# A change to a kernel

A Trainium2 kernel in raw Bass for eight cores. Each change is traced through the code before it is run; then its result is given, and at the end why.

## The inputs

From the reference program:

~~~python
kernel_name = 'mk_decoder_postln_d2_seqx_r8_97d042'
~~~

The reference program's inputs, by name, type and shape, before any split over the cores:

~~~text
x: float32 [32, 100, 256]
ctx_512: float32 [32, 1444, 64]
L0_attn_Wq: float32 [256, 256]
L0_attn_bq: float32 [256]
L0_attn_Wk: float32 [256, 256]
L0_attn_bk: float32 [256]
L0_attn_Wv: float32 [256, 256]
L0_attn_bv: float32 [256]
L0_attn_Wo: float32 [256, 256]
L0_attn_bo: float32 [256]
L0_xattn_Wq: float32 [256, 256]
L0_xattn_Wkv_expand: float32 [512, 64]
L0_xattn_Wout: float32 [256, 256]
L0_ffn_W1: float32 [1024, 256]
L0_ffn_W2: float32 [256, 1024]
L1_attn_w_norm: float32 [256]
L1_attn_w_qkv: float32 [384, 256]
L1_attn_w_out: float32 [256, 256]
L1_xattn_Wq: float32 [2048, 256]
L1_xattn_w_kc_q: float32 [16, 128, 192]
L1_xattn_w_kc_kv: float32 [16, 128, 64]
L1_xattn_W_qr: float32 [16, 192, 64]
L1_xattn_W_kr: float32 [16, 64, 64]
L1_xattn_Wo: float32 [256, 2048]
L1_ffn_w_gate: float32 [1024, 256]
L1_ffn_w_up: float32 [1024, 256]
L1_ffn_w_down: float32 [256, 1024]
~~~

## The kernel

This version passes the check below. Parts that the changes do not touch are left out, as marked.

~~~python
from contextlib import ExitStack
import numpy as np
import concourse.bass as bass
from concourse import mybir
F32 = mybir.dt.float32
F16 = mybir.dt.float16
BF16 = mybir.dt.bfloat16
ALU = mybir.AluOpType
ACT = mybir.ActivationFunctionType
AX = mybir.AxisListType
P = 128
CORES = 8
BY_BATCH = ("x", "ctx_512")
SLOTS = 4
HALF = SLOTS // 2
D = 256
DC = D // P
FF = 1024
FC = FF // P
LAT = 64
H0, HD0 = 16, 16
H1, KV1, HD1 = 32, 8, 8
HX, KX, QX, RX = 16, 128, 192, 64
QH = QX // 2
NKEY = 1444
NCH = 12
KP = -(-NKEY // NCH)
LASTK = NKEY - (KP - 1) * NCH
EPS = 1e-5
MAGIC = 12582912.0
QMAX, QMIN = 32767.0, -32768.0
ACT_SCALE = 0.1
PART1 = 4 * HD1
NEG = -1.0e30
HPB = 4
VROWS = P // HPB
SUM_ROW = HD0
NPIECE = 3
UH = 4
UNITS = HX // UH
PAIRS = NCH // 2
CPIECE = NCH // NPIECE
FRONT = (["xT0", "qk0", "v0", "kv_x0", "out_a0", "ln1", "xT1", "q_x0"]
# ... lines 44 to 48 left out
LAG = 1
LONG_LAG = 3
GROW = "hid_a"
SHRINK = "quant_xT"
STARTS = [t for t, stage in enumerate(FRONT) if not isinstance(stage, tuple) or stage[2] == "turn" or stage[1:] == (0, "scores")]
GROUPS = [FRONT[lo:hi] for lo, hi in zip(STARTS, STARTS[1:] + [len(FRONT)])]
def group_of(stage):
    return next(g for g, group in enumerate(GROUPS) if stage in group)
def lag_of(g):
    grown = max(0, g - group_of(GROW) + 1)
    shrunk = max(0, g - group_of(SHRINK) + 1)
    return max(LAG, min(LONG_LAG, LAG + grown) - shrunk)
def front_order():
    taken = 0
    for g in range(len(GROUPS)):
        for stage in GROUPS[g]:
            for j in range(HALF):
                yield stage, j
        while taken < g + 1 - lag_of(g):
            for stage in GROUPS[taken]:
                for j in range(HALF, SLOTS):
                    yield stage, j
            taken += 1
LATE = [stage for group in GROUPS[len(GROUPS) - LAG:] for stage in group]
def chunk_keys(c):
    return KP if c < LASTK else KP - 1
def chunk_at(c):
    return c * KP if c < LASTK else LASTK * KP + (c - LASTK) * (KP - 1)
def shape_constants(T):
    ident = np.eye(P, dtype=np.float32)
    causal = np.where(np.tril(np.ones((T, T), bool)), 0.0, NEG).astype(np.float32)
    def heads_of_rows(width):
        return (np.arange(P)[:, None] // width == np.arange(P // width)[None, :]).astype(np.float32)
    def picked(hd):
        picks = np.zeros((P, HPB, hd + 1), np.float32)
        for h in range(HPB):
            for d in range(hd):
                picks[h * VROWS + d, h, d] = 1.0
            picks[h * VROWS + SUM_ROW, h, hd] = 1.0
        return picks
# ... lines 89 to 91 left out
    cos1 = np.tile(np.concatenate([c, c], 1), (1, H1 + KV1)).astype(np.float32)
    sin1 = np.tile(np.concatenate([-s, s], 1), (1, H1 + KV1)).astype(np.float32)
# ... lines 94 to 101 left out
def decoder_kernel(nc, a):
    B, T, _ = a["x"].shape
    assert B == SLOTS and T <= P and HPB * T <= 512
    UQ = UH * T
    HU = UQ // 2
    with ExitStack() as ctx:
        def sb(name, shape, dt=F32):
            return ctx.enter_context(nc.sbuf_tensor(name, shape, dt))
        sems = {}
        def sem(name):
            if name not in sems:
                sems[name] = ctx.enter_context(nc.semaphore(name))
            return sems[name]
        ident = sb("ident_sb", [P, P])
        ident_b = sb("ident_b", [P, P], BF16)
        ident_h = sb("ident_h", [P, P], F16)
        ident_m = sb("ident_m", [P, P], F16)
        ones = sb("ones", [P, P])
# ... lines 120 to 142 left out
        NQKV = (H1 + 2 * KV1) * HD1
# ... lines 144 to 149 left out
        def per_slot(name, shape, dt=F32):
            return [sb(f"{name}{j}", shape, dt) for j in range(SLOTS)]
# ... lines 152 to 167 left out
        score_room = sb("scores", [P, SLOTS, HPB * T])
        scores = [score_room[0:T, j].rearrange("t (h k) -> t h k", h=HPB) for j in range(SLOTS)]
# ... lines 170 to 187 left out
        normed = attn
# ... lines 189 to 197 left out
        q_odd = [sb(f"q_odd{i}", [P, HU], F16) for i in range(2)]
        pmax = sb("pmax", [T, UH, NPIECE])
        umax = sb("umax", [T, UH], F16)
        prob_ring = sb("prob_ring", [P, 4, 2, UQ])
# ... lines 202 to 214 left out
        def part(rows, *shape):
            n = int(np.prod(shape))
            at = used[0]
            used[0] += n
            views = [r[0:rows, at:at + n] for r in room]
            if len(shape) == 2:
                views = [w.rearrange("p (a b) -> p a b", a=shape[0]) for w in views]
            return views
# ... lines 223 to 229 left out
        qrkr = part(QH, 2, LAT)
        cqk = part(KX, LAT)
        psum = ctx.enter_context(nc.psum_tensor("psum", [P, 8, 512], F32))
        SCORE = (0, 1)
        ACC = 2
        WORK = (3, 4, 5, 6, 7)
        LATE_BANKS = (5, 6, 7)
        front_bank = [psum[:, b, :] for b in (0, 5, 6, 7)]
        PVC = HPB * T
        def group_keys(j):
            return rot[j][:, H1 * HD1:].rearrange("t (g d) -> t g d", g=KV1).unsqueeze(2)\
                .broadcast_to([T, KV1, H1 // KV1, HD1])
# ... lines 242 to 256 left out
        ROTATE_AT = [FRONT[FRONT.index(first) + n] for first in (("x0", H0 // HPB - 1, "turn"), ("a1", 0, "turn"))
                     for n in range(4)]
        ROTATE_STEPS = range(6, 30, 3)
        ROUND_AT = "hid_b"
        PREP_FROM = "ln3"
        PREP_TO = "out_a1"
        PREP_SLOTS = (1, 3)
        prep_points = [(stage, j) for stage, j in front_order() if j in PREP_SLOTS
                       and FRONT.index(PREP_FROM) <= FRONT.index(stage) < FRONT.index(PREP_TO)]
        PREPARE = {prep_points[n * len(prep_points) // (3 * HX)]: n for n in range(3 * HX)}
        assert len(PREPARE) == 3 * HX
        def half_sem(name, j):
            return sem(f"{name}_{'ab'[j // HALF]}")
        def need(eng, name, j, r=0, R=1):
            eng.wait_ge(sem(name), j * R + r + 1)
        step_count = {"vector_step": 0, "pool_step": 0}
        def after_step(eng, name):
            step_count[name] += 1
            eng.wait_ge(sem(name), step_count[name])
        def need_round(eng, name, j, r, R):
            eng.wait_ge(half_sem(name, j), r * HALF + j % HALF + 1)
        EARLY_KEYS = {(("a1", 2 * n, "values"), SLOTS - 1): n for n in range(NPIECE)}
        EARLY_BANKS = (2, 4)
        def early_bank(n):
            return psum[:, EARLY_BANKS[n % len(EARLY_BANKS)], :]
        NORMS = ("ln1", "ln2", "ln3", "ln4")
        XNORMS = ("ln5", "final")
        def need_nth(eng, name, j, tag, tags):
            if tags is XNORMS:
                eng.wait_ge(sem(name), norm_order.index((tag, j, 0)) + 1)
            else:
                eng.wait_ge(half_sem(name, j), tags.index(tag) * HALF + j % HALF + 1)
        def norm_sem(name, j):
            return sem(name) if name.startswith("xnorm") else half_sem(name, j)
        NU = SLOTS * UNITS
        NPAIR = NU * PAIRS
        SUM_OPS = PAIRS
        def added(g):
            U, p = divmod(g, PAIRS)
            return U * SUM_OPS + max(p, 1)
        EARLY_HEADS = HX // 2 // UNITS * (UNITS - 1)
        MAX_AT = (0, 4, 6, 8, 10, UH * NPIECE, UH * NPIECE)
        def maxima_of(U, lo, hi):
            return [("max", U, k) for k in range(lo, hi)]
        FFN = [("gate", 0), ("up", 0), ("gate", 1), ("up", 1)]
        def between(U, p):
            uses = []
            j, u = divmod(U, UNITS)
            if p == 1 and U >= 1:
                uses.append([("sums", U - 1, 0)])
            if U + 1 < NU:
                uses += [maxima_of(U + 1, k, k + 2) for k in range(MAX_AT[p], MAX_AT[p + 1], 2)]
            if p == 3 and u == 0 and j > 0:
                uses.append([("out", j - 1, 0)])
            if u == 1 and j > 0 and p == 0:
                uses.append([("flip", j - 1, 0)])
            if u == 1 and 0 < j < SLOTS - 1 and 0 < p <= len(FFN):
                uses.append([(FFN[p - 1][0], j - 1, FFN[p - 1][1])])
            if u == 2 and 0 < j < SLOTS - 1 and p == 1:
                uses.append([("down", j - 1, 0)])
            if u == UNITS - 2 and 1 <= p <= NPIECE and 0 < j < SLOTS - 1:
                uses.append([("keys", j + 1, p - 1)])
            if p == 0 and u == UNITS - 2 and j + 1 < SLOTS:
                uses.append([("turn", j + 1, 0)])
            return uses
        def unit_items(g):
            U, p = divmod(g, PAIRS)
            j, u = divmod(U, UNITS)
            uses = between(U, p)
            chunks = [("chunk", n, 0) for n in (2 * g + 2, 2 * g + 3) if n < NU * NCH]
            late = [("out_begin", j, 0)] if g == NPAIR - 2 else []
            if g in ROTATE_STEPS:
                late.append(("rotate", 0, HALF * 4 + ROTATE_STEPS.index(g)))
            everything = [use for group in uses for use in group]
            if p == 0:
                items = chunks + [("pair", g, 0)] + everything + late
            elif p < PAIRS - 1:
                first, second, rest = uses[0] if uses else [], uses[1] if len(uses) > 1 else [], \
                    [use for group in uses[2:] for use in group]
                items = chunks[:1] + first + chunks[1:] + second + [("pair", g, 0)] + rest + late
            else:
                items = [("row", U + 1, 0)] if U + 1 < NU else []
                items += [("pair", g, 0), ("context", U, 0)] + chunks + everything
                items += [("query", U + 2, 0)] if U + 2 < NU else []
                items += late
            if j > 0 and (u, p) in NORM_AT and (j < SLOTS - 1 or u == 0):
                items.append((NORM_AT[u, p], j - 1, 0))
            return items
        NORM_AT = {(0, 3): "ln5", (0, 4): "ln5_end", (2, 1): "final", (2, 3): "final_end"}
        def opening():
            late = [("front", j, stage) for stage in LATE for j in range(HALF, SLOTS)]
            ends = [("front_end", j, 0) for j in range(SLOTS)]
            return ends[:1] + [("turn", 0, 0), ("ones", 1, 0)] + late + [("query", 0, 0)] + ends[1:] \
                + maxima_of(0, 0, UH * NPIECE) + [("row", 0, 0), ("query", 1, 0)] \
                + [("keys", 1, n) for n in range(NPIECE)] + [("chunk", 0, 0), ("chunk", 1, 0)]
        def tail():
            i, j = SLOTS - 2, SLOTS - 1
            return [("sums", NU - 1, 0), ("gate", i, 0), ("up", i, 0), ("out", j, 0), ("ln5", j, 0), ("gate", i, 1),
                    ("up", i, 1), ("ln5_end", j, 0), ("flip", j, 0), ("down", i, 0), ("gate", j, 0), ("final", i, 0),
                    ("up", j, 0), ("final_end", i, 0), ("gate", j, 1), ("up", j, 1), ("down", j, 0), ("final", j, 0),
                    ("final_end", j, 0)]
        ITEMS = opening() + [x for g in range(NPAIR) for x in unit_items(g)] + tail()
        norm_order = [item for item in ITEMS if item[0] in XNORMS]
        USES = ("keys", "query", "max", "row", "sums", "out", "flip", "gate", "up", "down", "turn")
        numbers = {x: n for n, x in enumerate(x for x in ITEMS if x[0] in USES and x[:2] != ("turn", 0))}
        switch = ITEMS.index(("front_end", SLOTS - 1, 0))
        before, last_in, bank_of = {}, {}, {}
        held = None
        for at, item in enumerate(ITEMS):
            if item in numbers and item not in bank_of or item[0] == "out_begin":
                free = [b for b in WORK if b != held and (at > switch or b not in LATE_BANKS)]
                b = min(free, key=lambda b: (last_in.get(b, -1), b))
                if item[0] == "out_begin":
                    item, held = ("out",) + item[1:], b
                before[item], bank_of[item], last_in[b] = last_in.get(b), b, numbers[item]
            elif item in bank_of:
                held = None
        def work_bank(item):
            return psum[:, bank_of[item], :]
        @block.sync
        def _(sp):
# ... lines 378 to 380 left out
            def load(pairs, name):
                for dst, src in pairs:
                    sp.dma_start(dst[:], src).then_inc(sem(name), 16)
# ... lines 384 to 387 left out
            def load_head(h):
                i = h % 2
                if h >= 2:
                    sp.wait_ge(sem("head_weights_used"), h - 1)
                for dst, src in ((w128_h[i], a["head_w128"][h]), (w96_h[i], a["head_w96"][h]), (w64_h[i], a["head_w64"][h])):
                    sp.dma_start(dst, src).then_inc(sem(f"head_weights{i}"), 16)
# ... lines 394 to 405 left out
                load_head(h)
            for j in (HALF - 1, SLOTS - 1):
                need(sp, "out_f0", j)
            for dst, src in late_loads:
                sp.dma_start(dst, src).then_inc(sem("late_weights"), 16)
            for j in range(SLOTS):
                need(sp, "final", j)
                sp.dma_start(a["out"][j], y[j][:]).then_inc(sem("stored"), 16)
            sp.wait_ge(sem("stored"), 16 * B)
        @block.tensor
        def _(pe):
            def mm(out, lhsT, rhs, start=True, stop=True):
                return nc.tensor.matmul(out, lhsT, rhs, start=start, stop=stop)
            pe.wait_ge(sem("constants_set"), 1)
            pe.wait_ge(sem("x_in"), 48)
            def prepare_head(n):
                h, third = divmod(n, 3)
                i = h % 2
                at = h % 2 * LAT
                if third == 0:
                    pe.wait_ge(sem(f"head_weights{i}"), 16 * 3 * (h // 2 + 1))
                    if h >= 1:
                        pe.wait_ge(sem("head_stored"), h)
                    for c in range(2):
                        last = mm(psum[0:QH, 1, c * LAT:(c + 1) * LAT], qrT_h[i][:, c * QH:(c + 1) * QH], krT_h[i])
                    last.then_inc(sem("qrkr"), 1)
                elif third == 1:
                    mm(psum[at:at + LAT, 3, 0:D], kckv_h[i], woT_h[i])
                    pe.wait_ge(sem("qrkr_sb"), h + 1)
                    for c in range(2):
                        last = mm(psum[0:KX, 1, 2 * LAT:3 * LAT], kcqT_h[i][:, c, :], qrkr[i][:, c, :], c == 0, c == 1)
                    last.then_inc(sem("cqk"), 1)
                else:
                    pe.wait_ge(sem("cqk_sb"), h + 1)
                    for c in range(DC):
                        last = mm(psum[:, 3, D + c * LAT:D + (c + 1) * LAT], wq_h[i][:, c * P:(c + 1) * P], cqk[i])
                    last.then_inc(sem("head_weights_used"), 1)
            def flip(out, src, dtype=F32):
                for c in range(DC):
                    last = nc.tensor.transpose(out[:, c * T:(c + 1) * T], src[:, c * P:(c + 1) * P],
                                               (ident if dtype == F32 else ident_b)[0:T, 0:T])
                return last
            def project(out, lhsT, rhs, chunks):
                for c in range(chunks):
                    last = mm(out, lhsT[:, c, :], rhs[:, c, :], c == 0, c == chunks - 1)
                return last
            def feature_major(out, w, src, cols):
                for n, m in enumerate(cols):
                    for c in range(DC):
                        last = mm(out[:, n * T:(n + 1) * T], w[:, c, m * P:(m + 1) * P], src[:, c, :],
                                  c == 0, c == DC - 1)
                return last
            def attention_round(j, stage):
                tag, r, half = stage
                heads, groups, hd, picks = (H0, H0, HD0, picks0) if tag == "x0" else (H1, KV1, HD1, picks1)
                R = heads // HPB
                bank = front_bank[j]
                if half == "scores":
                    if r == 0:
                        need(pe, "x0_qT" if tag == "x0" else "kT1_sb", j)
# ... lines 466 to 468 left out
                    need_round(pe, tag + "_kblock", j, r, R)
                    mm(bank[0:T, 0:HPB * T], ident_b[0:T, 0:T], mask[:], True, False)
                    if tag == "x0":
                        last = mm(bank[0:T, 0:HPB * T], qT[j][:, r // (P // HD0 // HPB), :],
                                  kblock[j][:, r % 2, :, :], False, True)
                    else:
                        last = mm(bank[0:T, 0:HPB * T], qpartsT[j][:, r, :], kblock1[j][:, r % 2, :, :], False, True)
                    last.then_inc(half_sem(tag + "_scores", j), 1)
                elif half == "values":
# ... lines 478 to 480 left out
                    for h in range(HPB):
                        last = mm(bank[h * VROWS:(h + 1) * VROWS, PVC:PVC + T], vaug[j][:, (r * HPB + h) * groups // heads, :],
                                  probsT[j][:, h, :])
                    last.then_inc(half_sem(tag + "_values", j), 1)
                else:
                    if half == "turn":
                        need_round(pe, tag + "_shifted", j, r, R)
                        for h in range(HPB):
                            last = nc.tensor.transpose(bank[0:T, h * T:(h + 1) * T], scores[j][:, h, :],
                                                       ident[0:T, 0:T])
                    if r > 0:
                        need_round(pe, tag + "_outT", j, r - 1, R)
                        last = mm(bank[0:T, PVC:PVC + HPB * (hd + 1)], outT[j], picks[:].rearrange("p h d -> p (h d)"))
                    last.then_inc(half_sem(tag + "_turned", j), 1)
            def front(j, stage):
# ... lines 496 to 498 left out
                elif stage == "xT0":
                    mm(bank[0:LAT, DC * T:(DC + 1) * T], ctx_head[:, j, :], ident[0:T, 0:T])
                    flip(bank, xf[j]).then_inc(sem("xT0"), 1)
                elif stage == "qk0":
# ... lines 503 to 509 left out
                elif stage == "kv_x0":
                    need(pe, "phi_v", j, 1, 2)
                    pe.wait_ge(sem("x0_weights"), 16 * len(x0_loads))
                    for m in range(DC):
                        mm(bank[:, m * T:(m + 1) * T], w_x0kv[:, m * P:(m + 1) * P], ctx_headT[j][:])
                    mm(bank[0:T, DC * T:DC * T + D], ctx_headT[j][:], w_x0kv[:, D:2 * D]).then_inc(sem("kv_x0"), 1)
                elif stage == "out_a0":
                    need(pe, "context0", j)
# ... lines 518 to 546 left out
                elif stage == "out_f0":
                    need(pe, "gelu", j)
                    project(bank[0:T, 0:D], hid[j], w_f0b, FC).then_inc(sem("out_f0"), 1)
                elif stage == "quant_xT":
                    need(pe, "quant_x", j)
                    flip(bank.bitcast(BF16), quant[j], BF16).then_inc(sem("quant_xT"), 1)
                elif stage == "qkv1":
                    need(pe, "quant_xT_sb", j)
                    project(bank[0:T, 0:NQKV], quantT[j], w_qkv_i, DC).then_inc(sem("qkv1"), 1)
                elif stage in ("qT1", "kT1"):
                    need(pe, "low1", j)
                    if stage == "kT1":
                        need(pe, "qT1_sb", j)
                    src = (qparts if stage == "qT1" else kparts)[j][:].rearrange("t h s d -> t (h s d)")
                    for r in range(H1 // HPB):
                        last = nc.tensor.transpose(bank.bitcast(F16)[:, r * T:(r + 1) * T],
                                                   src[:, r * P:(r + 1) * P], ident_h[0:T, 0:T])
                    last.then_inc(sem(stage), 1)
                elif stage == "quant_oT":
                    need(pe, "quant_o", j)
                    flip(bank.bitcast(BF16), quant[j], BF16).then_inc(sem("quant_oT"), 1)
                elif stage == "out_a1":
                    need(pe, "quant_oT_sb", j)
                    project(bank[0:T, 0:D], quantT[j], w_out_i, DC).then_inc(sem("out_a1"), 1)
            def project_heads(out, j, first, end):
                pe.wait_ge(sem("unit_out"), j * UNITS + end * UNITS // (HX // 2))
                for h in range(first, end):
                    last = mm(out[0:T, 0:D], ctxn[h // UH][:, h % UH * T:(h % UH + 1) * T], out_w[:, h, :],
                              h == 0, h == HX // 2 - 1)
                return last
            def turn_keys(out, j, k):
                for c in range(k * CPIECE, (k + 1) * CPIECE):
                    K, at = chunk_keys(c), chunk_at(c) - chunk_at(k * CPIECE)
                    last = nc.tensor.transpose(out[0:LAT, at:at + K], key[j][0:K, c, :], ident[0:K, 0:K])
                return last
            def early_keys(k):
                need(pe, "keys_rotated", 0)
                if k >= len(EARLY_BANKS):
                    pe.wait_ge(sem("early_low"), k - len(EARLY_BANKS) + 1)
                turn_keys(early_bank(k), 0, k).then_inc(sem("early_keys"), 1)
            def take(item):
                if before[item] is not None:
                    pe.wait_ge(sem("work_free"), before[item] + 1)
                elif bank_of[item] in LATE_BANKS:
                    need(pe, "ln4", SLOTS - 1)
                return work_bank(item)
            def score_chunk(n):
                U, c = divmod(n, NCH)
                j = U // UNITS
                if c == 0:
                    need(pe, "key_ones", j)
                    pe.wait_ge(sem("row_copied"), (U + 1))
                if n >= len(SCORE):
                    pe.wait_ge(sem("chunk_exp"), n - len(SCORE) + 1)
                K, at = chunk_keys(c), chunk_at(c)
                out = psum[0:K, SCORE[n % len(SCORE)], 0:UQ]
                mm(out, keyT_hi[j][:, at:at + K], q_hl[U % 2][:], True, False)
                mm(out, keyT_lo[j][:, at:at + K], q_hm[U % 2][:], False, True).then_inc(sem("chunk_scores"), 1)
            def value_pair(g):
                U, p = divmod(g, PAIRS)
                pe.wait_ge(sem("chunk_exp"), (2 * g + 2))
                if p == 0 and U >= 1:
                    pe.wait_ge(sem("context_copied"), U)
                for s in range(2):
                    c = 2 * p + s
                    K = chunk_keys(c)
                    for half in range(2):
                        last = mm(psum[half * LAT:(half + 1) * LAT, ACC, 0:HU], key[U // UNITS][0:K, c, :],
                                  prob[g % 4][0:K, s, half * HU:(half + 1) * HU], c == 0, c == NCH - 1)
                last.then_inc(sem("pairs_used"), 1)
            def walk(items):
                for item in items:
                    what, i, k = item
                    if item == ("out", SLOTS - 1, 0):
                        out = work_bank(item)
                    elif item in numbers:
                        out = take(item)
                    if what == "front":
                        front(i, k)
                    elif what == "out_begin":
                        project_heads(take(("out", i, 0)), i, 0, EARLY_HEADS)
                    elif what == "chunk":
                        score_chunk(i)
                    elif what == "pair":
                        value_pair(i)
                    elif what == "turn":
                        need(pe, "ln4", i)
                        if i == 0:
                            flip(front_bank[0], x[i]).then_inc(sem("xT4"), 1)
                        else:
                            flip(out, x[i]).then_inc(sem("work_ready"), 1)
                    elif what == "keys":
                        need(pe, "keys_rotated", i)
                        turn_keys(out, i, k).then_inc(sem("work_ready"), 1)
                    elif what == "query":
                        j, u = divmod(i, UNITS)
                        if u < 2:
                            need(pe, "xT4_sb", j)
                        for pair in range(UH // 2):
                            h = u * UH + 2 * pair
                            for c in range(DC):
                                last = mm(out[:, pair * T:(pair + 1) * T],
                                          score_w[:, c, h:h + 2, :].rearrange("p h l -> p (h l)"),
                                          xTx[j][:, c, :], c == 0, c == DC - 1)
                        last.then_inc(sem("work_ready"), 1)
                    elif what == "max":
                        j = i // UNITS
                        if k == 0:
                            pe.wait_ge(sem("q_high"), (i + 1))
                        pair, piece, odd = k // 2 // NPIECE, k // 2 % NPIECE, k % 2
                        lo, hi = chunk_at(piece * CPIECE), chunk_at((piece + 1) * CPIECE)
                        rows = slice(odd * LAT, (odd + 1) * LAT)
                        q = (q_odd if odd else q_hm)[i % 2][rows, pair * T:(pair + 1) * T]
                        mm(out[0:T, 0:hi - lo], q, keyT_hi[j][rows, lo:hi]).then_inc(sem("work_ready"), 1)
                    elif what == "row":
                        pe.wait_ge(sem("umax"), (i + 1))
                        for h in range(UH):
                            last = mm(out[LAT:LAT + 1, h * T:(h + 1) * T], umax[:, h:h + 1], ident_m[0:T, 0:T])
                        last.then_inc(sem("work_ready"), 1)
                    elif what == "sums":
                        if i < NU - 1:
                            pe.wait_ge(sem("prob_sum"), (i + 1) * SUM_OPS)
                            parts = [ptotal]
                        else:
                            pe.wait_ge(sem("prob_sum"), i * SUM_OPS + PAIRS - 2)
                            pe.wait_ge(sem("chunk_exp"), 2 * NPAIR)
                            parts = [psums[:, 0], psums[:, 1], prob[(NPAIR - 1) % 4][:, 0], prob[(NPAIR - 1) % 4][:, 1]]
                        for n, part_of in enumerate(parts):
                            K = KP if n < 2 else chunk_keys(NCH - 1)
                            for half in range(2):
                                last = mm(out[half * LAT:(half + 1) * LAT, 0:HU], ones[0:K, 0:LAT],
                                          part_of[0:K, half * HU:(half + 1) * HU], n == 0, n == len(parts) - 1)
                        last.then_inc(sem("work_ready"), 1)
# ... lines 680 to 686 left out
                        pe.wait_ge(sem("late_weights"), 16 * len(late_loads))
                        feature_major(out, w_f1g if what == "gate" else w_f1u, xTf, range(k * HPB, (k + 1) * HPB))\
                            .then_inc(sem("work_ready"), 1)
                    elif what == "down":
                        for c in range(FC):
                            if c % HPB == 0:
                                pe.wait_ge(sem("work_free"), numbers[("up", i, c // HPB)] + 1)
                            last = mm(out[0:T, 0:D], fhid[:, c // HPB, c % HPB * T:(c % HPB + 1) * T], w_f1d[:, c, :],
                                      c == 0, c == FC - 1)
                        last.then_inc(sem("work_ready"), 1)
            for stage, j in front_order():
                if (stage, j) == (ROUND_AT, 0):
                    pe.wait_ge(sem("wabs"), 1)
                    mm(psum[:, 3, 0:2], ones[:], wstat[:, 0:2]).then_inc(sem("wabs_sum"), 1)
                front(j, stage)
                if (stage, j) in PREPARE:
                    prepare_head(PREPARE[stage, j])
                if (stage, j) in EARLY_KEYS:
                    early_keys(EARLY_KEYS[stage, j])
            pe.wait_ge(sem("head_stored"), HX)
            walk(ITEMS)
        @block.scalar
        def _(act):
            def run(out, in_, func=ACT.Copy, **kw):
                return nc.scalar.activation(out, in_, func, **kw)
            def measure_weights():
                act.wait_ge(sem("a1_weights"), 16 * len(a1_loads))
                run(wtmp, w_qkv[:], ACT.Abs, accum_out=wstat[:, 0:1]).then_inc(sem("wabs_qkv"), 1)
                act.wait_ge(sem("wabs_qkv"), 1)
                run(wtmp[:, :, 0:D], w_out[:], ACT.Abs, accum_out=wstat[:, 1:2]).then_inc(sem("wabs"), 1)
            def prepare_head(n):
                h, third = divmod(n, 3)
                i = h % 2
                at = h % 2 * LAT
                if third == 0:
                    act.wait_ge(sem("qrkr"), h + 1)
                    run(qrkr[i].rearrange("p c d -> p (c d)"), psum[0:QH, 1, 0:2 * LAT]).then_inc(sem("qrkr_sb"), 1)
                elif third == 1:
                    act.wait_ge(sem("cqk"), h + 1)
                    run(cqk[i], psum[:, 1, 2 * LAT:3 * LAT]).then_inc(sem("cqk_sb"), 1)
                else:
                    if h == 0:
                        act.wait_ge(sem("wround"), 6)
                    act.wait_ge(sem("head_weights_used"), h + 1)
                    run(out_w[at:at + LAT, h // UH * 2 + h % UH // 2, :], psum[at:at + LAT, 3, 0:D])
                    run(score_w[:, :, h, :], psum[:, 3, D:D + DC * LAT].rearrange("p (c d) -> p c d", c=DC))\
                        .then_inc(sem("head_stored"), 1)
            def two(src):
                return src[:, 0:DC * T].rearrange("p (c t) -> p c t", c=DC)
            def front(j, stage):
                bank = front_bank[j]
                if isinstance(stage, tuple):
                    tag, r, half = stage
                    R, hd = (H0 // HPB, HD0) if tag == "x0" else (H1 // HPB, HD1)
                    if half == "values":
                        need_round(act, tag + "_values", j, r, R)
                        run(outT[j], bank[:, PVC:PVC + T]).then_inc(half_sem(tag + "_outT", j), 1)
                    elif half != "scores":
                        need_round(act, tag + "_turned", j, r, R + 1)
                        if half == "turn":
                            run(probsT[j][:], bank[0:T, 0:HPB * T].rearrange("p (h t) -> p h t", h=HPB), ACT.Exp,
                                scale=hd ** -0.5).then_inc(half_sem(tag + "_exp", j), 1)
# ... lines 749 to 780 left out
                elif stage == "normed":
                    need(act, "ln3", j)
                    run(normed[j][:], xf[j][:], ACT.Square, accum_out=stat[j][:, 10:11]).then_inc(sem("squares"), 1)
                elif stage in ("quant_xT", "quant_oT"):
                    need(act, stage, j)
# ... lines 786 to 798 left out
            def copy_keys(j, k, w):
                lo, hi = chunk_at(k * CPIECE), chunk_at((k + 1) * CPIECE)
                run(keyT_hi[j][0:LAT, lo:hi], w[0:LAT, 0:hi - lo])
                run(keyT_hi[j][LAT:P, lo:hi], w[0:LAT, 0:hi - lo]).then_inc(sem("key_again"), 1)
            def early_keys(k):
                need(act, "a1_v", 0)
                act.wait_ge(sem("early_keys"), k + 1)
                copy_keys(0, k, early_bank(k))
            def exp_chunk(n):
                g, s = divmod(n, 2)
                act.wait_ge(sem("chunk_scores"), (n + 1))
                if g >= 4:
                    act.wait_ge(sem("pairs_used"), (g - 3))
                    act.wait_ge(sem("prob_sum"), added(g - 4))
                K = chunk_keys(n % NCH)
                run(prob[g % 4][0:K, s, :], psum[0:K, SCORE[n % len(SCORE)], 0:UQ], ACT.Exp).then_inc(sem("chunk_exp"), 1)
            def walk(items):
                for item in items:
# ... lines 817 to 821 left out
                    elif what == "context":
                        act.wait_ge(sem("pairs_used"), (i + 1) * PAIRS)
                        u = i % UNITS
                        run(ctxn[u // 2][:, u % 2 * HU:(u % 2 + 1) * HU], psum[:, ACC, 0:HU]).then_inc(sem("context_copied"), 1)
                    elif item == ("turn", 0, 0):
                        act.wait_ge(sem("xT4"), 1)
                        run(xTx[0][:], two(front_bank[0])).then_inc(sem("xT4_sb"), 1)
                    elif what in ("turn", "keys", "query", "flip", "gate"):
# ... lines 830 to 835 left out
                        elif what == "query":
                            even, odd = w[0:LAT, 0:HU], w[LAT:P, 0:HU]
                            run(q_hm[i % 2][0:LAT, 0:HU], even)
                            run(q_odd[i % 2][LAT:P, :], odd).then_inc(sem("q_high"), 1)
                            run(q_hm[i % 2][0:LAT, HU:UQ], odd)
                            run(q_hl[i % 2][0:LAT, 0:HU], even)
                            run(q_hl[i % 2][0:LAT, HU:UQ], odd).then_inc(sem("q_again"), 1)
                        elif what == "flip":
                            run(xTf[:], two(w)).then_inc(sem("xT5_sb"), 1)
# ... lines 845 to 856 left out
        def _(dve):
            V = nc.vector
# ... lines 859 to 882 left out
            def variance(j, tag, tags, name, t, st):
                V.bn_stats(st[:, 0:6], t[:]).then_inc(sem("vector_step"), 1)
                after_step(dve, "vector_step")
                V.bn_aggr(st[:, 6:8], st[:, 0:6]).then_inc(norm_sem(name + "_var", j), 1)
            def normalise(j, tag, tags, name, out, t, st):
                need_nth(dve, name + "_rstd", j, tag, tags)
                V.tensor_scalar(out[:], t[:], st[:, 6:7], st[:, 9:10], ALU.subtract, ALU.mult).then_inc(sem(tag), 1)
            def residual(j, ready, tag):
                need(dve, ready, j)
                V.tensor_tensor(xf[j][:], front_bank[j][0:T, 0:D], xf[j][:], ALU.add).then_inc(sem("vector_step"), 1)
                after_step(dve, "vector_step")
                variance(j, tag, NORMS, "norm", xf[j], stat[j])
            def attention_round(j, stage):
                tag, r, half = stage
                heads, hd = (H0, HD0) if tag == "x0" else (H1, HD1)
                R = heads // HPB
# ... lines 899 to 935 left out
            def front(j, stage):
# ... lines 937 to 963 left out
                elif stage == "out_f0":
                    residual(j, "out_f0", "ln3")
                elif stage in ("ln1", "ln2", "ln3"):
                    normalise(j, stage, NORMS, "norm", xf[j], xf[j], stat[j])
                elif stage in ("hid_a", "hid_b"):
# ... lines 969 to 973 left out
                    if half:
# ... lines 975 to 978 left out
                        V.tensor_scalar(hid[j][:], hid[j][:], MAGIC, ACT_SCALE, ALU.subtract, ALU.mult)\
                            .then_inc(sem("grid"), 1)
                elif stage == "quant_x":
                    need(dve, "rms", j)
                    dve.wait_ge(sem("rotary"), 16 * len(rotary_loads))
                    scaled = V.scalar_tensor_tensor(out=normed[j][:], in0=xf[j][:], scalar=stat[j][:, 13:14],
                                                    in1=w_norm[:], op0=ALU.mult, op1=ALU.mult)
                    if j % HALF == HALF - 1:
                        scaled.then_inc(sem("vector_step"), 1)
                        after_step(dve, "vector_step")
                        quantise((j - 1, j), normed, 6, "quant_x")
                elif stage == "qkv1":
                    need(dve, "qkv1", j)
                    V.tensor_scalar(qkv[j][:], bank[0:T, 0:NQKV], stat[j][:, 11:12], None, ALU.mult)\
                        .then_inc(sem("qkv1_sb"), 1)
                elif stage == "rope":
                    need(dve, "rot_sin", j)
                    n = (H1 + KV1) * HD1
                    V.tensor_tensor(qkv[j][:, 0:n], qkv[j][:, 0:n], cos1[:], ALU.mult).then_inc(sem("vector_step"), 1)
                    after_step(dve, "vector_step")
                    V.tensor_tensor(rot[j][:], rot[j][:], qkv[j][:, 0:n], ALU.add).then_inc(sem("rotated"), 1)
                elif stage == "low1":
                    need(dve, "high1", j)
                    q = rot[j][:, 0:H1 * HD1].rearrange("t (h d) -> t h d", d=HD1)
                    V.tensor_tensor(qparts[j][:, :, 1, :], q, qparts[j][:, :, 0, :], ALU.subtract)
                    V.tensor_tensor(kparts[j][:, :, 2, :].rearrange("t (g r) d -> t g r d", g=KV1), group_keys(j),
                                    kparts[j][:, :, 0, :].rearrange("t (g r) d -> t g r d", g=KV1), ALU.subtract)\
                        .then_inc(sem("low1"), 1)
                elif stage == "kT1":
                    need(dve, "kT1", j)
                    V.tensor_copy(kpartsT[j][:], bank.bitcast(F16)[:, 0:H1 // HPB * T].rearrange("p (r t) -> p r t", t=T))\
                        .then_inc(sem("kT1_sb"), 1)
                elif stage == "quant_o":
                    if j % HALF == HALF - 1:
                        need_round(dve, "a1_attn", j, H1 // HPB - 1, H1 // HPB)
                        quantise((j - 1, j), attn, 7, "quant_o")
                elif stage == "out_a1":
                    need(dve, "out_a1", j)
                    V.scalar_tensor_tensor(out=xf[j][:], in0=bank[0:T, 0:D], scalar=stat[j][:, 11:12],
                                           in1=xf[j][:], op0=ALU.mult, op1=ALU.add).then_inc(sem("vector_step"), 1)
                    after_step(dve, "vector_step")
                    variance(j, "ln4", NORMS, "norm", xf[j], stat[j])
            def ones_row(j):
                V.memset(keyT_lo[j][LAT:LAT + 1, :], 1.0).then_inc(sem("key_ones"), 1)
            def lower_keys(j, k, w):
                dve.wait_ge(sem("key_again"), j * NPIECE + k + 1)
                lo, hi = chunk_at(k * CPIECE), chunk_at((k + 1) * CPIECE)
                return V.tensor_tensor(keyT_lo[j][0:LAT, lo:hi], w[0:LAT, 0:hi - lo], keyT_hi[j][0:LAT, lo:hi],
                                       ALU.subtract)
            def walk(items):
                def after(item):
                    dve.wait_ge(sem("work_free"), numbers[item] + 1)
                for item in items:
                    what, i, k = item
                    if item in numbers:
                        w = work_bank(item)
                        if what in ("gate", "turn", "flip"):
                            dve.wait_ge(sem("work_free"), numbers[item])
                        else:
                            dve.wait_ge(sem("work_ready"), numbers[item] + 1)
                    if what == "front":
                        front(i, k)
                    elif what == "ones":
                        ones_row(i)
                    elif what == "front_end":
                        normalise(i, "ln4", NORMS, "norm", x[i], xf[i], stat[i])
                    elif what == "turn" and i > 0:
                        need(dve, "xT4_sb", i)
                        dve.sem_inc(sem("work_free"), 1)
                    elif what == "flip":
                        need(dve, "xT5_sb", i)
                        dve.sem_inc(sem("work_free"), 1)
                    elif what == "gate":
                        need(dve, "tanh", i, k, 2)
                        V.scalar_tensor_tensor(out=fhid[:, k, :], in0=fhid[:, k, :], scalar=1.0, in1=w[:, 0:HPB * T],
                                               op0=ALU.add, op1=ALU.mult).then_inc(sem("work_free"), 1)
                    elif what == "up":
                        dve.wait_ge(sem("work_free"), numbers[("gate", i, k)] + 1)
                        V.scalar_tensor_tensor(out=fhid[:, k, :], in0=w[:, 0:HPB * T], scalar=0.5, in1=fhid[:, k, :],
                                               op0=ALU.mult, op1=ALU.mult)\
                            .then_inc(sem("work_free"), 1)
                    elif what == "down":
                        V.tensor_tensor(y[i][:], w[0:T, 0:D], y[i][:], ALU.add).then_inc(sem("work_free"), 1)
                        after(item)
                    elif what == "keys":
                        if k == 0 and i > 1:
                            ones_row(i)
                        lower_keys(i, k, w).then_inc(sem("work_free"), 1)
                    elif what == "query":
                        dve.wait_ge(sem("q_again"), (i + 1))
                        V.tensor_tensor(q_hl[i % 2][LAT:P, 0:HU], w[0:LAT, 0:HU], q_hm[i % 2][0:LAT, 0:HU], ALU.subtract)
                        V.tensor_tensor(q_hl[i % 2][LAT:P, HU:UQ], w[LAT:P, 0:HU], q_odd[i % 2][LAT:P, :], ALU.subtract)\
                            .then_inc(sem("work_free"), 1)
                    elif what == "max":
                        pair, piece, odd = k // 2 // NPIECE, k // 2 % NPIECE, k % 2
                        h, p = odd * (UH // 2) + pair, piece
                        if k == 0 and i > 0:
                            dve.wait_ge(sem("umax"), i)
                        V.tensor_reduce(pmax[:, h, p:p + 1],
                                        w[0:T, 0:chunk_at((p + 1) * CPIECE) - chunk_at(p * CPIECE)],
                                        AX.X, ALU.max).then_inc(sem("work_free"), 1)
                        if k == UH * NPIECE - 1:
                            after(item)
                            V.tensor_reduce(umax[:], pmax[:], AX.X, ALU.max).then_inc(sem("umax"), 1)
                    elif what == "row":
                        V.tensor_copy(q_hm[i % 2][LAT:LAT + 1, :], w[LAT:LAT + 1, 0:UQ]).then_inc(sem("work_free"), 1)
                        after(item)
                        dve.sem_inc(sem("row_copied"), 1)
                    elif what == "sums":
# ... lines 1088 to 1091 left out
                        dve.wait_ge(sem("context_copied"), (i + 1))
                        u = i % UNITS
                        c = ctxn[u // 2][:, u % 2 * HU:(u % 2 + 1) * HU]
                        V.tensor_tensor(c, c, drec[:], ALU.mult).then_inc(sem("unit_out"), 1)
# ... lines 1096 to 1106 left out
            for stage, j in front_order():
# ... lines 1108 to 1113 left out
                if (stage, j) == ("hid_a", SLOTS - 1):
                    ones_row(0)
            walk(ITEMS)
        @block.gpsimd
        def _(pool):
            G = nc.gpsimd
            G.memset(ones[:], 1.0)
            G.memset(mhalf[:], -0.5)
            G.memset(eps[:], EPS)
# ... lines 1123 to 1129 left out
            def root(j, tag, tags, name, st):
                need_nth(pool, name + "_var", j, tag, tags)
                G.tensor_tensor(st[:, 8:9], st[:, 7:8], eps[0:T, :], ALU.add).then_inc(sem("pool_step"), 1)
                after_step(pool, "pool_step")
                G.tensor_tensor(st[:, 9:10], st[:, 8:9], mhalf[0:T, :], ALU.pow).then_inc(norm_sem(name + "_rstd", j), 1)
            def block_keys(j, tag, r):
                heads, rows, blocks, keysT = (H0, rows0, kblock, kT0) if tag == "x0" else (H1, rows1, kblock1, kpartsT)
                per = rows.shape[1] // HPB
                if r >= 2:
                    need_round(pool, tag + "_scores", j, r - 2, heads // HPB)
                at = r % per * HPB
                G.tensor_tensor(blocks[j][:, r % 2, :, :],
                                keysT[j][:, r // per:r // per + 1, :].broadcast_to([P, HPB, T]),
                                rows[:, at:at + HPB].unsqueeze(2).broadcast_to([P, HPB, T]), ALU.mult)\
                    .then_inc(half_sem(tag + "_kblock", j), 1)
            def front(j, stage):
                if isinstance(stage, tuple):
                    tag, r, half = stage
                    if half == "scores" and r + 1 < (H0 if tag == "x0" else H1) // HPB:
                        block_keys(j, tag, r + 1)
                elif stage == "kv_x0":
                    need(pool, "kT0", j)
                    block_keys(j, "x0", 0)
                elif stage in ("out_a0", "out_x0", "out_f0", "out_a1"):
                    tag = {"out_a0": "ln1", "out_x0": "ln2", "out_f0": "ln3", "out_a1": "ln4"}[stage]
                    root(j, tag, NORMS, "norm", stat[j])
                elif stage == "normed":
                    need(pool, "squares", j)
                    G.tensor_tensor(stat[j][:, 12:13], stat[j][:, 10:11], per_d[0:T, :], ALU.mult)\
                        .then_inc(sem("pool_step"), 1)
                    after_step(pool, "pool_step")
                    G.tensor_tensor(stat[j][:, 14:15], stat[j][:, 12:13], eps[0:T, :], ALU.add)\
                        .then_inc(sem("pool_step"), 1)
                    after_step(pool, "pool_step")
                    G.tensor_tensor(stat[j][:, 13:14], stat[j][:, 14:15], mhalf[0:T, :], ALU.pow)\
                        .then_inc(sem("rms"), 1)
                elif stage == "qkv1":
                    need(pool, "qkv1_sb", j)
                    n = (H1 + KV1) * HD1
                    q3 = qkv[j][:, 0:n].rearrange("t (h d) -> t h d", d=HD1)
                    r3 = rot[j][:].rearrange("t (h d) -> t h d", d=HD1)
                    s3 = sin1[:].rearrange("t (h d) -> t h d", d=HD1)
                    half = HD1 // 2
                    G.tensor_tensor(r3[:, :, 0:half], q3[:, :, half:HD1], s3[:, :, 0:half], ALU.mult)
                    G.tensor_tensor(r3[:, :, half:HD1], q3[:, :, 0:half], s3[:, :, half:HD1], ALU.mult)\
                        .then_inc(sem("rot_sin"), 1)
                    G.tensor_copy(vaug[j][:, 0:KV1, 0:HD1], qkv[j][:, n:].rearrange("t (g d) -> t g d", g=KV1))\
                        .then_inc(sem("a1_v"), 1)
                elif stage == "kT1":
                    need(pool, "kT1_sb", j)
                    block_keys(j, "a1", 0)
# ... lines 1181 to 1199 left out
            def add_probabilities(g):
# ... lines 1201 to 1206 left out
                K = chunk_keys(2 * p)
# ... lines 1208 to 1216 left out
            def walk(items):
                for item in items:
                    what, i, k = item
                    if what == "front":
                        front(i, k)
                    elif what == "rotate":
                        rotate_keys(*pieces[k])
                    elif what == "pair":
                        add_probabilities(i)
                    elif what in ("ln5", "final"):
                        root(i, what, XNORMS, "xnorm", xstat[i])
# ... lines 1228 to 1233 left out
def kernel(**inputs):
# ... lines 1235 to 1237 left out
    T = v["x"].shape[1]
# ... lines 1239 to 1256 left out
    for name, arr in v.items():
# ... lines 1258 to 1261 left out
        args[name] = nc.dram_tensor(f"in_{name}", shape, mybir.dt.from_np(arr.dtype), kind="ExternalInput").ap()
    per_core = v["x"].shape[0] // CORES
    args["out"] = nc.dram_tensor("out_x", (per_core,) + v["x"].shape[1:], F32, kind="ExternalOutput").ap()
# ... lines 1265 to 1270 left out
~~~

## The check

Each version is built for the chip and then run in the instruction-level simulator with its race detector on. The run must end, and the outputs must be finite and agree with the reference within bounds. A version can fail by a data race, a semaphore race, a deadlock, NaN or inf, wrong values, a read of memory that it has not written, or a refusal by the build. The simulator fills memory that was never written with NaN and refuses most reads of bytes that still belong to an earlier tile.

## Change 1, to the kernel above

~~~diff
--- before.py
+++ after.py
@@ -275,6 +275,9 @@
             eng.wait_ge(sem(name), step_count[name])
         def need_round(eng, name, j, r, R):
             eng.wait_ge(half_sem(name, j), r * HALF + j % HALF + 1)
+        FILL = {"ln3": 1, "normed": 2, "quant_x": 3, "quant_xT": 1, "qkv1": 1, "rope": 2, "low1": 2, "qT1": 1, "kT1": 1,
+                "kT1_pause": 3, ("a1", 0, "scores"): 2, ("a1", 1, "scores"): 2, "quant_o": 3, "out_a1": 2}
+        FILL_TURN, FILL_QUERY, FILL_MAX, FILL_ROW, FILL_CHUNK = 4, 4, 2, 4, 4
         EARLY_KEYS = {(("a1", 2 * n, "values"), SLOTS - 1): n for n in range(NPIECE)}
         EARLY_BANKS = (2, 4)
         def early_bank(n):
@@ -314,7 +317,7 @@
                 uses.append([(FFN[p - 1][0], j - 1, FFN[p - 1][1])])
             if u == 2 and 0 < j < SLOTS - 1 and p == 1:
                 uses.append([("down", j - 1, 0)])
-            if u == UNITS - 2 and 1 <= p <= NPIECE and 0 < j < SLOTS - 1:
+            if u == UNITS - 2 and 1 <= p <= NPIECE and j < SLOTS - 1:
                 uses.append([("keys", j + 1, p - 1)])
             if p == 0 and u == UNITS - 2 and j + 1 < SLOTS:
                 uses.append([("turn", j + 1, 0)])
@@ -346,9 +349,9 @@
         def opening():
             late = [("front", j, stage) for stage in LATE for j in range(HALF, SLOTS)]
             ends = [("front_end", j, 0) for j in range(SLOTS)]
-            return ends[:1] + [("turn", 0, 0), ("ones", 1, 0)] + late + [("query", 0, 0)] + ends[1:] \
+            return ends[:1] + [("turn", 0, 0)] + late + [("query", 0, 0)] + ends[1:] \
                 + maxima_of(0, 0, UH * NPIECE) + [("row", 0, 0), ("query", 1, 0)] \
-                + [("keys", 1, n) for n in range(NPIECE)] + [("chunk", 0, 0), ("chunk", 1, 0)]
+                + [("chunk", 0, 0), ("chunk", 1, 0)]
         def tail():
             i, j = SLOTS - 2, SLOTS - 1
             return [("sums", NU - 1, 0), ("gate", i, 0), ("up", i, 0), ("out", j, 0), ("ln5", j, 0), ("gate", i, 1),
@@ -418,6 +421,10 @@
                 return nc.tensor.matmul(out, lhsT, rhs, start=start, stop=stop)
             pe.wait_ge(sem("constants_set"), 1)
             pe.wait_ge(sem("x_in"), 48)
+            filler = ones[:].bitcast(BF16)
+            def fill(n):
+                for _ in range(2 * n):
+                    mm(psum[:, 1, 2 * P:4 * P], ident_b[:], filler)
             def prepare_head(n):
                 h, third = divmod(n, 3)
                 i = h % 2
@@ -621,8 +628,13 @@
                         out = work_bank(item)
                     elif item in numbers:
                         out = take(item)
+                    if what == "row" and i == 0:
+                        fill(FILL_ROW)
+                    if what == "chunk" and i == 0:
+                        fill(FILL_CHUNK)
                     if what == "front":
                         front(i, k)
+                        fill(FILL.get(k, 0))
                     elif what == "out_begin":
                         project_heads(take(("out", i, 0)), i, 0, EARLY_HEADS)
                     elif what == "chunk":
@@ -633,6 +645,7 @@
                         need(pe, "ln4", i)
                         if i == 0:
                             flip(front_bank[0], x[i]).then_inc(sem("xT4"), 1)
+                            fill(FILL_TURN)
                         else:
                             flip(out, x[i]).then_inc(sem("work_ready"), 1)
                     elif what == "keys":
@@ -649,6 +662,8 @@
                                           score_w[:, c, h:h + 2, :].rearrange("p h l -> p (h l)"),
                                           xTx[j][:, c, :], c == 0, c == DC - 1)
                         last.then_inc(sem("work_ready"), 1)
+                        if i == 0:
+                            fill(FILL_QUERY)
                     elif what == "max":
                         j = i // UNITS
                         if k == 0:
@@ -658,6 +673,8 @@
                         rows = slice(odd * LAT, (odd + 1) * LAT)
                         q = (q_odd if odd else q_hm)[i % 2][rows, pair * T:(pair + 1) * T]
                         mm(out[0:T, 0:hi - lo], q, keyT_hi[j][rows, lo:hi]).then_inc(sem("work_ready"), 1)
+                        if i == 0 and odd:
+                            fill(FILL_MAX)
                     elif what == "row":
                         pe.wait_ge(sem("umax"), (i + 1))
                         for h in range(UH):
@@ -699,6 +716,7 @@
                     pe.wait_ge(sem("wabs"), 1)
                     mm(psum[:, 3, 0:2], ones[:], wstat[:, 0:2]).then_inc(sem("wabs_sum"), 1)
                 front(j, stage)
+                fill(FILL.get(stage, 0))
                 if (stage, j) in PREPARE:
                     prepare_head(PREPARE[stage, j])
                 if (stage, j) in EARLY_KEYS:
@@ -1038,8 +1056,6 @@
                             dve.wait_ge(sem("work_ready"), numbers[item] + 1)
                     if what == "front":
                         front(i, k)
-                    elif what == "ones":
-                        ones_row(i)
                     elif what == "front_end":
                         normalise(i, "ln4", NORMS, "norm", x[i], xf[i], stat[i])
                     elif what == "turn" and i > 0:
@@ -1061,7 +1077,7 @@
                         V.tensor_tensor(y[i][:], w[0:T, 0:D], y[i][:], ALU.add).then_inc(sem("work_free"), 1)
                         after(item)
                     elif what == "keys":
-                        if k == 0 and i > 1:
+                        if k == 0:
                             ones_row(i)
                         lower_keys(i, k, w).then_inc(sem("work_free"), 1)
                     elif what == "query":
~~~

### Trace

1. The hunks in order.
 - New tables `FILL`, `FILL_TURN`, `FILL_QUERY`, `FILL_MAX`, `FILL_ROW`, `FILL_CHUNK`.
 - `between`: the guard `0 < j < SLOTS - 1` on `keys` becomes `j < SLOTS - 1`.
 - `opening`: `("ones", 1, 0)` and the three `("keys", 1, n)` go.
 - PE: `filler = ones[:].bitcast(BF16)`, and `fill(n)` issues 2n matmuls into `psum[:, 1, 2 * P:4 * P]`, with no semaphore.
 - PE walk: fills around row 0, chunk 0, late fronts, turn 0, query 0 and the odd maxima of unit 0.
 - PE front loop: a fill after each listed stage.
 - DVE walk: the `ones` branch goes, and `ones_row(i)` now runs at `k == 0` for every keyed slot.

2. Are the filler's operands legal and written? `ones` is [128,128] fp32, so as bf16 it is [128,256]. The output is columns 256 to 511 of bank 1, 256 wide and fp32, inside one 2 KiB bank. The stationary `ident_b[:]` is [128,128] BF16. An fp32 1.0 splits into the halves 0x0000 and 0x3F80, both finite. `G.memset(ones[:], 1.0)` runs on Pool, and PE waits on `constants_set` first. The write of `ident_b` is in left-out lines; the printed score matmul uses `ident_b[0:T, 0:T]` well before `ln3`. No printed line shows its other rows unwritten.

3. Does a fill disturb another accumulation in bank 1? The Trainium skill's PSUM page says a `first_mm` matmul clears the written-bits of the whole bank in its quadrants. Bank 1 groups are `qrkr` (each start and stop), `cqk` (c = 0, 1 back to back) and score chunks (two matmuls back to back). Each is issued inside one function with no fill between its members, and the same page says matmul writes land in issue order. A cleared bit under finished data leaves that data readable, and every later group begins with start=True. The partial sums are intact.

4. Does a fill overwrite bytes someone still needs? `prepare_head` uses bank 1 columns 0 to 127 and 128 to 191. Fills use 256 to 511. Score chunks use `0:UQ`, and if UQ exceeds 256 they share columns with fills. The last fill stands before chunk 0, in bank 0; chunk 1 is the first to write bank 1, later on the same engine. No fill follows it, since row 0, chunk 0, query 0 and the unit 0 maxima all lie in `opening()`. No bytes clash.

5. Can ACT read bank 1 while a fill writes it? `last.then_inc(sem("qrkr"), 1)` releases ACT's `run(qrkr[i]..., psum[0:QH, 1, 0:2 * LAT])`. PREPARE points run from `ln3` to just before `out_a1`, and the filled stages lie largely in that range. After third 0 at `("ln3", 1)`, PE may reach another slot or stage and fill without waiting for `qrkr_sb`; that wait stands only in third 1. So a write to bank 1 columns 256 on can overlap ACT's read of columns 0 to 127 on the same quadrants. By bytes the two are disjoint. By bank they are not ordered, and the skill's PSUM page calls this a collision on the chip. Whether the checker counts by bank or by bytes is the open point.

6. Do printed lines elsewhere tell how bank sharing is treated? In the attention round, `turn` waits on `_shifted`, transposes into `bank[0:T, h*T...]`, and only then waits on `_outT` for round r-1, whose ACT copy reads `bank[:, PVC:PVC + T]` of the same bank. No printed line orders that read before the transposes. Left-out lines 466 to 468 and 478 to 480 might. This suggests disjoint columns of one bank are tolerated, without proving it. The exposure of step 5 stays possible, not certain.

7. After the front loop PE waits `head_stored` for HX. ACT's store of head 15 follows its bank 1 reads on one FIFO queue, so walk fills meet no reader of bank 1.

8. Moved keys: where do they land? For j = 0, u = 2 (U = 2), p = 1, 2, 3 emit `("keys", 1, 0..2)`. `("turn", 1, 0)` is at p = 0. PE's `need(pe, "keys_rotated", 1)` concerns slot 1; `ROTATE_STEPS` 6 to 27 carry pieces from `HALF * 4` = 8 on, in keeping with slots 2 and 3. Slot 1's rotation is thus in the front, before the walk. No wait cycle arises.

9. Who writes slot 1's keys before the first read? The first maxima of unit 4 are emitted in `between(3, p)`, one unit later. They wait `q_high` for unit 4; ACT's query 4 is emitted at U = 2, p = 5, after its key copies at p = 1 to 3, on a strict FIFO. `keyT_hi[1]` is ready. `keyT_lo[1]` is read by the first chunk of unit 4, n = 48, issued at g = 23. It waits `key_ones` at 2 and `row_copied` at 5; DVE's row 4 follows its lower-key writes at U = 2.

10. Do the counts survive? `key_again` for slot 1 is expected at 4, 5, 6, after the early three. Slot 2 keeps 7 to 9. `key_ones` goes slot 0 in the front, then slots 1, 2, 3 at `k == 0`: four increments in slot order. `numbers`, `before` and `bank_of` are rebuilt from ITEMS, so `work_free` and `work_ready` are renumbered for all engines together.

11. Could the removed items leave an early bank unguarded? Query 0 takes bank 3, and after the switch max 0 takes bank 4, as before, since the keys stood later in the opening. Later first uses of banks 5 to 7 still meet `need(pe, "ln4", SLOTS - 1)`. PE, ACT and DVE walk the same ITEMS at U = 2, the pattern already printed for j = 1. No cycle.

12. Weighing: the key move holds on every schedule. The riskiest new access is the fill into bank 1 beside ACT's `qrkr` and `cqk` reads. Its closing line is `psum[:, 1, 2 * P:4 * P]`, disjoint from columns 0 to 191, if the checker goes by bytes. A bank conflict would be the first fault met otherwise. The printed attention round, sharing a bank the same way, tips the forecast to a pass, with real doubt.

Verdict before the run: it passes the check (chance of passing: 62 in 100).

### Result

The version failed with a data race.

~~~text
PsumBankConflict: PSUM bank conflict (core 0): Activation READ(psum) and the earlier PE WRITE(psum) both use PSUM bank 1, partitions 0-31, and nothing orders them: the earlier instruction is PE instruction #387 and engine Activation is only synchronized with PE instructions through #379.
Prior Instruction I-712 :  PE Matmult out=[dt.float32@psum_set+768:[[4096, 128], [1, 256]]] in=[dt.bfloat16@ones_set:[[256, 128], [1, 256]], dt.bfloat16@ident_b_set:[[128, 128], [1, 128]]] start_tensor_calc=True stop_tensor_calc=True tile_size=(128, 128) tile_position=(0, 0) 
Current Instruction I-4161 : ACT Activation wait:S[qrkr]>=1 out=[dt.float32@prob_ring_set+1088:[[3200, 96], [1, 128]]] in=[dt.float32@psum_set+512:[[4096, 96], [1, 128]], 0, 1, 0] func=ActivationFunctionType.Copy  update:S[qrkr_sb]++1
~~~

## Trying a fix

Step 5 found this: I-712 is a fill at `psum+768`, bank 1 column 256; I-4161 is ACT's `qrkr` copy from `psum+512`, column 0. Order holds through PE #379, not #387. Fills need banks without open readers: 4 until early key 1, `ACC` from `quant_o`.

~~~diff
--- before.py
+++ after.py
@@ -423,7 +423,7 @@
             pe.wait_ge(sem("x_in"), 48)
             filler = ones[:].bitcast(BF16)
-            def fill(n):
+            def fill(n, b=ACC):
                 for _ in range(2 * n):
-                    mm(psum[:, 1, 2 * P:4 * P], ident_b[:], filler)
+                    mm(psum[:, b, 2 * P:4 * P], ident_b[:], filler)
             def prepare_head(n):
                 h, third = divmod(n, 3)
@@ -717,5 +717,5 @@
                     mm(psum[:, 3, 0:2], ones[:], wstat[:, 0:2]).then_inc(sem("wabs_sum"), 1)
                 front(j, stage)
-                fill(FILL.get(stage, 0))
+                fill(FILL.get(stage, 0), ACC if stage in ("quant_o", "out_a1") else EARLY_BANKS[1])
                 if (stage, j) in PREPARE:
                     prepare_head(PREPARE[stage, j])
~~~

Bank 4 has no printed reader before early key 1 at round 2. Bank 2 is filled only after early key 2 at round 4; the round 7 `_shifted` wait likely orders its readers before `quant_o`. Value pair 0 comes after every fill and starts its own group. No semaphore count changes. The risk is a left-out user of bank 2 or 4, or late early-key readers in left-out lines, which makes a pass likely but not certain. Chance of passing: 80 in 100.

The patched version passed the check.

The run confirms that the bank 1 pair was the fault and that nothing else fails; the patched version was not run on a chip. The patch cures it: every fill stays, no wait is added, and both `EARLY_BANKS` remain. That `_shifted` orders bank 2's early-key readers before the `quant_o` fills was a guess at left-out lines, as was the absence of a left-out user of bank 2 or 4 beside the fills; the pass agrees with both. The split between banks 4 and 2 was not tested part by part. The printed lines show no other place to mend.

## Why change 1 failed

The rule is that two engines may not use one PSUM bank in the same 32-partition quadrant unless a wait orders them; column ranges do not matter. It comes from the Trainium skill's PSUM page. Before the change, the printed lines put no bank 1 write between third 0's `qrkr` matmuls and third 1's wait on `qrkr_sb`.

A chip can be harmed too, where the two accesses meet in time: that page measured TensorE-write against ScalarE-read collisions even at disjoint columns, with an error and mostly wrong reads. This kernel was not run on one.

The trace in hindsight. Step 6 went wrong. It argued that the attention round "suggests disjoint columns of one bank are tolerated, without proving it", from a missing printed wait although lines of that round are left out. Step 12 then let this outweigh step 5, which had found the exact pair.

The page cited in step 5 already decides it: collisions go by bank and quadrant, disjoint columns included, and the result reports the conflict as a data race. The printed `PREPARE` places third 0 of head 0 at `("ln3", 1)`, and `FILL` covers the stages after it, so fills before third 1 were visible. Step 6's "possible, not certain", said of the exposure of step 5, was also too weak, since the detector asks for an order, not an actual overlap.

Step 4 is right about bytes, which was not the deciding question. The patched version leaves the key move of steps 8 to 11 as it was and passes.

To carry over. When filler matmuls are added to a PSUM bank, list every ACT or DVE read or write of that bank in the quadrants the fillers write, and find the wait that orders each of them before or after every filler; disjoint columns do not close the question.
